# A change to a kernel

A Trainium2 kernel in raw Bass. Each change is traced through the code before it is run; then its result is given, and at the end why.

## The inputs

From the reference program:

~~~python
kernel_name = 'mk_conv_preact_d2_conv_nchw64_r2_6f18e0'
~~~

The reference program's inputs, by name, type and shape:

~~~text
x: float32 [8, 32, 80, 80]
L0_conv_w_off: float32 [18, 32, 3, 3]
L0_conv_b_off: float32 [18]
L0_conv_w_dcn: float32 [32, 32, 3, 3]
L0_conv_b_dcn: float32 [32]
L0_conv_gamma: float32 [32]
L0_conv_beta: float32 [32]
L0_conv_run_mean: float32 [32]
L0_conv_run_var: float32 [32]
L1_conv_w_om1: float32 [27, 32, 3, 3]
L1_conv_b_om1: float32 [27]
L1_conv_w_dcn1: float32 [32, 32, 3, 3]
L1_conv_bn1_g: float32 [32]
L1_conv_bn1_b: float32 [32]
L1_conv_bn1_m: float32 [32]
L1_conv_bn1_v: float32 [32]
L1_conv_w_om2: float32 [27, 32, 3, 3]
L1_conv_b_om2: float32 [27]
L1_conv_w_dcn2: float32 [32, 32, 3, 3]
L1_conv_bn2_g: float32 [32]
L1_conv_bn2_b: float32 [32]
L1_conv_bn2_m: float32 [32]
L1_conv_bn2_v: float32 [32]
~~~

## The kernel

This version passes the check below. Parts that the changes do not touch are left out, as marked.

~~~python
import numpy as np
import concourse.bass as bass
from concourse import mybir
from contextlib import ExitStack
from collections import namedtuple
B, C, H, W = 8, 32, 80, 80
HALVES, IMG = 2, 4
PAIRS = 4
P = IMG * C
R2 = 2 * C
TAPS, GROUPS, TPG = 9, 3, 3
PW = W + 2
LEAD = PW + 2
ITS, BT = 9, 6
LASTP = 108
ENTRIES = BT * (128 * (ITS - 1) + LASTP)
PADLEN = LEAD + ENTRIES + PW + 2
CORNERS = 4
ROW = CORNERS * C
TS = 16
TR, TC = 16, 8
TX = W // TC
NT = W // TS
TILES = NT * NT
UNITS = 4
IDXS = UNITS * TAPS
XL = 26 * 256
DENSE = 26
SH = 5
RUN = SH * R2
EDGE = 200
WENT = ENTRIES + EDGE
NTB = 3
GBUF = 3
TAPB = 3
PREP = 13
TENTS, TENTS_AT = 4, 8
REACH = 1.0
EPS = 1e-5
CHUNKS = 4
STRIPS, SROWS, SCOLS, SFIRST = 12, 4, 64, 16
WY = 10
# ... lines 43 to 49 stand in the diff
TAPW1 = WY1 * C
L0, C1, C2 = 0, 1, 2
NO = {L0: 18, C1: 27, C2: 27}
(P_BDCN, P_GAMMA, P_BETA, P_MEAN, P_VAR, P_G1, P_B1, P_M1, P_V1, P_G2, P_B2, P_M2, P_V2) = range(13)
NPAR = 13
Seg = namedtuple("Seg", "z kind s p first src dst table tiles")
Slot = namedtuple("Slot", "seg t0 dt q")
Step = namedtuple("Step", "seg t q u v po i n prep before closes ahead wg drain built")
Round = namedtuple("Round", "g s k u v built pairs")
ALL = tuple(range(TILES))
REST = tuple(t for t in ALL if t // NT in (0, 4) or t % NT == 4)
GATHERED = [tuple(t for t in ALL if p not in C1_ROWS or t % NT == 4
                  or not C1_ROWS[p][0] <= t // NT * TS < C1_ROWS[p][1]) for p in range(PAIRS)]
HALF_STRIPS = [(C1_ROWS[p][1] - C1_ROWS[p][0]) // 2 if p in C1_ROWS else 0 for p in range(PAIRS)]
def build_program(nc, x, w_off, b_off, w_dcn, par, ident_d, base_y_d, base_x_d, bbase_d, out):
    f32, i32, u32 = mybir.dt.float32, mybir.dt.int32, mybir.dt.uint32
    ALU, ACT = mybir.AluOpType, mybir.ActivationFunctionType
    xo = [nc.dram_tensor(f"xo{i}", (2, 2, TAPS, 128), f32, kind="Internal") for i in range(2)]
    xo1 = [nc.dram_tensor(f"xo1_{i}", (2, 2, TAPS, 128), f32, kind="Internal") for i in range(2)]
    x1 = nc.dram_tensor("x1", (P, H * PW), f32, kind="Internal").ap()
    wtabs = [nc.dram_tensor(f"wtab{h}", (2 * WENT, R2), f32, kind="Internal") for h in range(HALVES)]
    tables = [nc.dram_tensor(f"table{g}", (2 * ENTRIES, R2), f32, kind="Internal").ap() for g in range(2 * PAIRS)]
    ctx = ExitStack()
    with ctx:
        def sb(name, shape, dt=f32):
            return ctx.enter_context(nc.sbuf_tensor(name, shape, dt))
        def ps(name, shape):
            return ctx.enter_context(nc.psum_tensor(name, shape, f32))
        def sem(name):
            return ctx.enter_context(nc.semaphore(name))
        X = sb("X", [P, HALVES, XL])
        PADS = [sb(f"PAD{i}", [P, PADLEN]) for i in range(3)]
        PAD = [p[:, LEAD:] for p in PADS]
        XIN = PADS[1][:, 0:H * W]
        G = sb("G", [128, UNITS, TAPS, ROW])
        SUM = sb("SUM", [128, 2, TAPS, C])
        IDX = sb("IDX", [128, GBUF, IDXS], u32)
        W4 = sb("W4", [128, 2, IDXS, CORNERS])
        FMAX = sb("FMAX", [128, IDXS * 2])
        FLAG = sb("FLAG", [1, 1], i32)
        CHK = sb("CHK", [128, 2])
        MASK = sb("MASK", [128, UNITS, TAPS])
        Q = sb("Q", [128, IDXS, 2])
        QI = sb("QI", [128, IDXS, 2], i32)
        QF = sb("QF", [128, IDXS, 2])
        SIDE3 = sb("SIDES", [128, 8 * IDXS])
        SIDES = SIDE3[:, 0:6 * IDXS].rearrange("p (n two s) -> p n two s", two=2, s=3)
        GT = SIDE3[:, 6 * IDXS:8 * IDXS].rearrange("p (n two) -> p n two", two=2)
        SIDES_C2 = SIDE3[:, 0:4 * IDXS].rearrange("p (n two s) -> p n two s", two=2, s=2)
        GT_C2 = SIDE3[:, 0:2 * IDXS].rearrange("p (n two) -> p n two", two=2)
        WEIGHTS = [W4[:, 0], W4[:, 1], SIDE3[:, 4 * IDXS:8 * IDXS].rearrange("p (n s) -> p n s", s=CORNERS)]
        FLAT = sb("FLAT", [128, IDXS])
        OFFS = sb("OFFS", [128, 2, 128])
        SAMP = sb("SAMP", [TPG * C, 2, GROUPS, 128])
        T1 = sb("T1", [P, 2, 256])
        TB = [sb(f"TB{i}", [128, 2, BT * R2]) for i in range(NTB)]
        IDENT = sb("IDENT", [128, 128])
        BASE_Y = sb("BASE_Y", [128, NT * TAPS])
        BASE_X = sb("BASE_X", [128, 2 * NT * TAPS])
        BBASE = sb("BBASE", [128, IDXS])
        ARENA = sb("ARENA", [128, 8060])
        def arena(at, n):
            return ARENA[:, at:at + n]
        def offset_weights(at, s):
            return arena(at, TAPS * IMG * NO[s]).rearrange("p (k o) -> p k o", k=TAPS)
        WOFF = [offset_weights(0, L0), offset_weights(648, C1), offset_weights(7088, C2)]
        W9 = arena(1620, 648).rearrange("p (q n s) -> p q n s", q=2, n=IDXS)
        WIN = [arena(2268 + 1600 * i, 1600).rearrange("p (d f) -> p d f", d=SH) for i in range(2)]
        PROD = [arena(5468 + 864 * i, 864).rearrange("p (s c) -> p s c", s=9) for i in range(GROUPS)]
        TXF = [ARENA[0:W, 2304 * i:2304 * (i + 1)] for i in range(2)]
        TXB = [t.rearrange("p (b k n) -> p b k n", b=2, k=TAPS) for t in TXF]
        def spare(at, n, rows_=128):
            return PADS[1][0:rows_, 5120 + at:5120 + at + n]
        def lent(at, n, rows_=128):
            return X[0:rows_, 0, at:at + n]
        def lent_at(p):
            first, end = C1_ROWS[p]
            return 2 * C * (end - first + WY1 + 1)
        XT1 = {p: lent(0, lent_at(p), W).rearrange("p (b y c) -> p b y c", b=2, c=C) for p in C1_ROWS}
        TX1F = {p: [lent(lent_at(p) + 1152 * i, 1152, W) for i in range(2)] for p in C1_ROWS}
# ... lines 130 to 224 left out
        tx1_abs = sem("tx1_abs")
        tx1_ready = sem("tx1_ready")
        taps1 = sem("taps1")
# ... lines 228 to 257 left out
        GSEG = ([Seg(main, "g", C1, p, sum(len(t) for t in GATHERED[:p]), p // 2, (2, 0)[p // 2], p, GATHERED[p]) for p in range(PAIRS)]
# ... lines 259 to 268 left out
        def following(seg):
            if seg.kind == "c":
                return None
            line = DSEG if seg.kind == "d" else SSEG if seg.kind == "s" else GSEG if seg.z is main else FSEG[seg.p // 2]
            at = line.index(seg) + 1
            if at == len(line) or (seg.z is not main):
                return None
            return line[at]
        def columns(i):
            return LASTP if i == ITS - 1 else 128
        def rows(p):
            return slice(R2 * (p % 2), R2 * (p % 2) + R2)
        def rect(t):
            return (t // NT) * (TS * PW) + (t % NT) * TS
        def padded(buf, off):
            return PAD[buf][:, bass.ds(off, TS * PW)].rearrange("p (r c) -> p r c", c=PW)[:, :, 0:TS]
        def pad_tile(seg, t):
            rect2 = PADS[seg.dst][rows(seg.p), bass.ds(rect(tile(seg, t)) + LEAD + PW + 1, TS * PW)]
            return rect2.rearrange("p (r c) -> p r c", c=PW)[:, :, 0:TS].rearrange("p r (s c) -> p s r c", c=TC)
        def x_tile(seg, t):
            rect2 = X[rows(seg.p), seg.p // 2, bass.ds(rect(tile(seg, t)), TS * PW)]
            return rect2.rearrange("p (r c) -> p r c", c=PW)[:, :, 0:TS].rearrange("p r (s c) -> p s r c", c=TC)
        def strip_row(seg, t):
            return (C1_ROWS[seg.p][0] if seg.kind == "c" else SFIRST) + SROWS * t
        def half_out(seg, t):
            at = LEAD + (strip_row(seg, t // 2) + t % 2 * 2 + 1) * PW + 1
            return PADS[seg.dst][rows(seg.p), at:at + 2 * PW].rearrange("p (r c) -> p r c", c=PW)[:, :, 0:SCOLS]
        def column_groups(p):
            first, end = C1_ROWS[p]
            r0, r1 = first - 1 - BELOW1, end + 1 + WY1 - 1 - BELOW1
            return r0, [(r, min(8, r1 - r)) for r in range(r0, r1, 8)]
        def column_evacs(p, half):
            return sum((len(column_groups(j)[1]) + 1 - half) // 2 for j in C1_ROWS if j <= p)
        def x_strip(seg, t):
            at = strip_row(seg, t) * PW
            return X[rows(seg.p), seg.p // 2, at:at + SROWS * PW].rearrange("p (r c) -> p r c", c=PW)[:, :, 0:SCOLS]
        def strip4(ap):
            return ap.rearrange("p (r c) -> p r c", c=SCOLS)
        def x_flat(seg, t):
            return X[rows(seg.p), seg.p // 2, bass.ds(t * 256, 256)]
        def flat4(ap):
            return ap.rearrange("p (s r c) -> p s r c", s=2, c=TC)
        def x_rows(ps_, h, r0, r1):
            return X[ps_, h, 0:H * PW].rearrange("p (r c) -> p r c", c=PW)[:, r0:r1, 0:W]
        def interior(ps_, buf, r0, r1):
            return PADS[buf][ps_, LEAD + PW:LEAD + PW + H * PW].rearrange("p (r c) -> p r c", c=PW)[:, r0:r1, 1:1 + W]
        def past(n, least):
            return not (isinstance(n, int) and n < least)
        def out_slot(seg, po):
            return OUT[0][:, po * 256:(po + 1) * 256] if seg.z is main and seg.s == C2 else OUT[po][:, 0:256]
        def out_tile(seg, po):
            return out_slot(seg, po)[rows(seg.p), :]
        SETUP = 15
        NORM = 21
        def norm_mark(k):
            return SETUP + NORM * k + 18
        def tile(seg, t):
            return seg.tiles[t] if isinstance(t, int) else t
        def loop(eng, on, count, slots, n0, u0, v0):
            z = slots[0].seg.z
            assert len(slots) % 2 == 0
            for slot_ in slots:
                assert slot_.t0 + 2 + slot_.dt * (count - 1) < len(slot_.seg.tiles)
            with eng.Fori(0, count) as j:
                before = None
                for i, slot_ in enumerate(slots):
                    seg, t, k = slot_.seg, slot_.t0 + slot_.dt * j, len(slots) * j + i
                    n = n0 + k
                    u, v, po = u0 + k, v0 + UNITS * k, (u0 + i) % 2
                    prep = (seg, t + 2, slot_.q, n, seg.first + t + 2)
                    on.consume(Step(seg, t, slot_.q, u, v, po, seg.first + t, n, prep, before, i + 1 == len(slots), None, 0, False, 0))
                    before = (seg, t, u, po)
            k = count * len(slots)
            return n0 + k, u0 + k, v0 + UNITS * k
        def mix(on, c, kinds, gseg, at, dseg, at_d, cseg, at_c):
            before = None
            for i, kind in enumerate(kinds):
                seg = {"g": gseg, "d": dseg, "c": cseg}[kind]
                t = {"g": at, "d": at_d, "c": at_c}[kind] + kinds[:i].count(kind)
                prep = ahead = None
                if kind == "c":
                    if t % 2 and t + 1 < len(seg.tiles):
                        prep = (seg, t // 2 + 1, 0, c.n, seg.first // 2 + t // 2 + 1)
                else:
                    seg2, t2 = seg, t + 2
                    if t2 >= len(seg.tiles):
                        seg2, t2 = following(seg), t2 - len(seg.tiles)
                    prep = seg2 and (seg2, t2, buffer_of(seg2, t2), c.n, seg2.first + t2)
                if kinds[i + 1:i + 2] == "c":
                    ahead = (cseg, at_c + kinds[:i].count("c"))
                step = Step(seg, t, buffer_of(seg, t), c.u, c.v, c.u % 2, seg.first + t, c.n, prep, before, i + 1 == len(kinds),
                            ahead, c.wg, c.drain, c.built)
                {"g": on.consume, "d": on.consume_dense, "c": on.consume_half}[kind](step)
                before = (seg, t, c.u, c.u % 2)
                c.n += prep is not None
                c.u += 1
                c.v += 2 if kind == "c" else UNITS
                if kind != "g":
                    c.wg += 6 if kind == "c" else 12
                    c.drain = kind == "c"
                if kind == "c":
                    c.half += 1
        def buffer_of(seg, t):
            if seg.tiles is REST:
                return slot(seg, t)
            return (seg.first + t) % 2
        def slots_of(kinds, gseg, at, dseg, at_d):
            res = []
            for i, kind in enumerate(kinds):
                k, dt = kinds[:i].count(kind), kinds.count(kind)
                seg, t = (dseg, at_d + k) if kind == "d" else (gseg, at + k)
                res.append(Slot(seg, t, dt, (seg.first + t) % 2))
            return res
        def builds(on, its, kb, seg, windows):
            for i in its:
                on.build_step(kb, i, seg, windows)
        KB = {("w", 0): 0, ("t", 0): 1, ("w", 1): 2}
        KB.update({("t", g): g + 2 for g in range(1, 2 * PAIRS)})
        KB_GENERAL = 2 * PAIRS + 2
        ENDS = {}
        class Count:
            def __init__(self):
                self.n = self.u = self.v = self.wg = self.half = self.built = 0
                self.drain = False
                self.pairs = 0
        def builds_of(on, c, its, kb, seg, windows):
            for i in its:
                on.build_step(kb, i, seg, windows, halves=c.half, upto=c.pairs)
            c.built += len(its)
        def schedule(eng, on):
            c = Count()
            on.norm(0, 0, None, XIN)
            builds_of(on, c, range(ITS), KB["w", 0], DSEG[0], True)
            for q in range(2):
                on.prepare(DSEG[0], q, q, q, q)
            c.n = 2
            mix(on, c, "d" * DENSE, None, 0, DSEG[0], 0, None, 0)
            on.norm(1, 0, 0, None, c.u)
            for q in range(2):
                on.prepare(GSEG[0], q, q, c.n + q, q)
            c.n += 2
            builds_of(on, c, range(ITS), KB["t", 0], GSEG[0], False)
            g, d = GSEG[0], DSEG[1]
            on.norm(2, 1, None, None)
            for k in range(2):
                builds_of(on, c, WBUILD[k], KB["w", 1], DSEG[2], True)
                mix(on, c, MIXED, g, 11 * k, d, 13 * k, None, 0)
            on.norm(3, 0, 1, None, c.u)
            on.spill()
            for k in range(2):
                mix(on, c, "g", g, 22 + k, None, 0, None, 0)
                builds_of(on, c, WBUILD[k], KB["t", 1], GSEG[1], False)
            mix(on, c, "g", g, 24, None, 0, None, 0)
            ENDS[0] = c.u
            for p in C1_ROWS:
                g, s = GSEG[p], CSEG[p]
                on.columns1(p, c.built, c.half)
                c.pairs = p
                on.prepare(s, 0, 0, c.n, s.first // 2)
                c.n += 1
                if p < PAIRS - 1:
                    mix(on, c, MIXED_C, g, 0, DSEG[p + 1], 0, s, 0)
# ... lines 431 to 439 stand in the diff
                        mix(on, c, "gcgc", g, 2 * k, None, 0, s, 2 * k)
                        builds_of(on, c, range(3 * k, 3 * k + 3), KB["t", PAIRS], GSEG[PAIRS], False)
                    mix(on, c, "gc" * 10 + "g", g, 6, None, 0, s, 6)
                ENDS[p] = c.u
            on.unlend(c.half)
            assert (c.n, c.u, c.v, c.wg, c.half) == (PREPS_C2, U_C2, V_C2, WG_C2, HALF)
            strips_and_tiles(on, c.n, c.u)
        def strips_and_tiles(on, n, u):
            on.calibrate(n)
            on.prepare(SSEG[0], 0, 0, n, 0)
            n += 1
            built = ITS * (KB["t", PAIRS] + 1)
            on.columns(0, built, 0)
            on.first_strip()
            for p in range(PAIRS):
                g, s = GSEG[PAIRS + p], SSEG[p]
                before = None
                for k in range(STRIPS):
                    if k == 2 and p:
                        on.pair_done(p - 1)
                    now = Round(g, s, k, u, V_C2 + UNITS * (u - U_C2), built, p + 1)
                    sprep = next_strip(s, k, n)
                    n += sprep is not None
                    gprep = next_gathered(g, k, n)
                    n += gprep is not None
                    on.round_(now, before, sprep, gprep, k == STRIPS - 1)
                    before, u = now, u + 2
                    if p + 1 < PAIRS and k < ITS:
                        if k == 0:
                            on.finished(ENDS[p + 1])
                        on.build_step(KB["t", PAIRS + p + 1], k, GSEG[PAIRS + p + 1], False, s.first + k + 1, p + 1)
                        built += 1
                if p + 1 < PAIRS:
                    on.columns(p + 1, built, s.first + STRIPS)
                else:
                    on.check(s.first + STRIPS)
                gprep = next_gathered(g, STRIPS, n)
                on.consume(Step(g, STRIPS, slot(g, STRIPS), u, V_C2 + UNITS * (u - U_C2), u % 2, g.first + STRIPS, n, gprep, None, True, None, 0, False, 0))
                n, u = n + (gprep is not None), u + 1
            on.pair_done(PAIRS - 1)
        def slot(g, t):
            return (g.first + t - C1_TILES) % GBUF
        def next_gathered(seg, t, n):
            t += 2
            if t >= len(seg.tiles):
                t, seg = t - len(seg.tiles), following(seg)
            return seg and (seg, t, slot(seg, t), n, seg.first + t)
        def next_strip(seg, t, n):
            t += 1
            if t >= STRIPS:
                t, seg = 0, following(seg)
            return seg and (seg, t, t % 2, n, seg.first + t)
        def paired(seg, t):
            return seg.z is main and isinstance(t, int)
        def turned(seg, t):
            m_out = 2 * NO[seg.s]
            each = 64 if paired(seg, t) else m_out
            return OFFT[:, 0:2 * each].rearrange("p (tt r) -> p tt r", tt=2)[:, :, 0:m_out].rearrange("p tt (im o) -> p tt im o", im=2)
        def unit(now, b, kind):
            return now.v + 2 * b + kind
        def strip_unit(b):
            return b // 2 * 2 + 1 - b % 2
        def general_path(eng, on):
            k = 6
            on.restore()
            for h in range(HALVES):
                n = u = 0
                for i, seg in enumerate(FSEG[h]):
                    if i == 0:
                        on.norm(k, h, None, None)
                        k += 1
                    if seg.s == C1:
                        on.norm(k, h, seg.p % 2, None, u, seg.z)
                        k += 1
                    if seg.s == C2:
                        on.finished(u, seg.z)
                    builds(on, range(ITS), KB_GENERAL + 6 * h + i, seg, False)
                    for q in range(2):
                        on.prepare(seg, q, (seg.first + q) % 2, n + q, seg.first + q)
                    n += 2
# ... lines 520 to 546 left out
        def _(sp):
# ... lines 548 to 585 left out
            def windows_ready(h):
                for k in range(NTB):
                    sp.wait_ge(stored[k], 16 * ITS // NTB * (KB["w", h] + 1))
# ... lines 589 to 715 left out
        def _(pool):
# ... lines 717 to 728 left out
            def gather_segment(seg, kb):
                for k in range(NTB):
                    pool.wait_ge(stored[k], 16 * ITS // NTB * (kb + 1))
                count, bufs = len(seg.tiles), GBUF if seg.tiles is REST else 2
                first = buffer_of(seg, 0)
                with pool.Fori(0, count // bufs) as j:
                    for i in range(bufs):
                        gather_tile(seg, seg.first + i + bufs * j, (first + i) % bufs)
                assert count % bufs == 1
                gather_tile(seg, seg.first + count - 1, (first + count - 1) % bufs)
# ... lines 739 to 748 left out
            for g, seg in enumerate(GSEG):
                gather_segment(seg, KB["t", g])
# ... lines 751 to 756 left out
        def _(pe):
            class on:
# ... lines 759 to 797 left out
                def columns1(p, built, halves):
# ... lines 799 to 805 left out
                    for j, (row, count) in enumerate(groups):
                        pe.wait_ge(xt1_evac[j % 2], start[j % 2] + j // 2)
                        for r in range(count):
# ... lines 809 to 974 left out
                def calibrate(n):
                    pe.wait_ge(main.out_read, U_C2 + 2)
                    pe.wait_ge(weighted1, 18 * HALF)
                    for e in tb_evac:
                        pe.wait_ge(e, ITS * (KB["t", PAIRS] + 1))
# ... lines 980 to 1048 left out
                def round_(now, before, sprep, gprep, closes):
                    masks = min(now.g.first + now.k + 2, GSEG[-1].first + len(REST))
# ... lines 1051 to 1096 left out
        def _(act):
            class on:
# ... lines 1099 to 1123 left out
                def columns1(p, built, halves):
# ... lines 1125 to 1128 left out
                    for j, (row, count) in list(enumerate(groups))[0::2]:
                        act.wait_ge(xt1_psum, start + j + 1)
                        nc.scalar.activation(XT1[p][:, :, row - r0:row - r0 + count, :],
                                             BTP[0][0:W, 0:count * R2].rearrange("p (y b c) -> p b y c", y=count, b=2), ACT.Copy).then_inc(xt1_evac[0], 1)
                def tents1(seg, t):
                    h = seg.first + t
                    for im in range(2):
                        tx = TX1F[seg.p][im]
                        act.wait_ge(tx1_loaded[im], 16 * (h + 1))
                        nc.scalar.activation(tx, tx, ACT.Abs, bias=NEGP1).then_inc(tx1_abs, 1)
                        act.wait_ge(tx1_abs, 2 * h + im + 1)
                        nc.scalar.activation(tx, tx, ACT.Relu, bias=ONE1, scale=-1.0).then_inc(tx1_ready, 1)
# ... lines 1141 to 1224 left out
                    ps_ = rows(seg.p)
                    act.wait_ge(main.pre_gelu, now.u + kind - U_C2 + 1)
                    nc.scalar.activation(T1[ps_, po], T1[ps_, po], ACT.Gelu).then_inc(main.out_read, 1)
                def residuals(now):
                    g, s, k, u = now.g, now.s, now.k, now.u
                    ps_, h = rows(g.p), g.p // 2
                    act.wait_ge(main.tile_done, u + 1)
                    nc.scalar.activation(flat4(T1[ps_, u % 2]), x_tile(g, k), ACT.Identity,
                                         bias=GN2[ps_, h:h + 1], scale=GNS[ps_, h:h + 1]).then_inc(main.ident_ready, 1)
                    act.wait_ge(main.tile_done, u + 2)
                    nc.scalar.activation(strip4(T1[ps_, (u + 1) % 2]), x_strip(s, k), ACT.Identity,
                                         bias=GN2[ps_, h:h + 1], scale=GNS[ps_, h:h + 1]).then_inc(main.ident_ready, 1)
                def round_(now, before, sprep, gprep, closes):
                    si = now.s.first + now.k
                    if before:
                        on.take_samples(before, UNITS - 1)
                    on.tents(si, 1)
                    if sprep:
                        on.offsets(*sprep)
                    if before:
                        on.gelu(before, 0)
                    on.take_samples(now, 0)
                    if sprep:
                        on.mask(*sprep)
                    if before:
                        on.gelu(before, 1)
                    on.take_samples(now, 1)
                    if sprep:
                        on.tents(si + 1, 0)
                    if gprep:
                        on.offsets(*gprep)
                    on.take_samples(now, 2)
                    on.residuals(now)
                    if gprep:
                        on.mask(*gprep)
                    if closes:
                        on.take_samples(now, UNITS - 1)
                        on.gelu(now, 0)
                        on.gelu(now, 1)
                def pair_done(p):
                    pass
                def restore():
                    pass
                def dense_done(u):
                    pass
                def consume(step):
                    seg, t, u, po, prep = step.seg, step.t, step.u, step.po, step.prep
                    z, s, ps_, h = seg.z, seg.s, rows(seg.p), seg.p // 2
                    if s == C2:
                        act.wait_ge(z.tile_done, u + 1)
                        nc.scalar.activation(flat4(T1[ps_, po]), x_tile(seg, t), ACT.Identity,
                                             bias=GN2[ps_, h:h + 1], scale=GNS[ps_, h:h + 1]).then_inc(z.ident_ready, 1)
                    for b in range(UNITS):
                        act.wait_ge(z.reduced, UNITS * step.i + b + 1 + 2)
                        on.samples(step, b)
                        if prep and b == 2:
                            on.offsets(*prep)
                        if step.ahead and b == 1:
                            on.tents1(*step.ahead)
                    if s == C2:
                        act.wait_ge(z.pre_gelu, c2_count(seg, t, u) + 1)
                        nc.scalar.activation(T1[ps_, po], T1[ps_, po], ACT.Gelu).then_inc(z.out_read, 1)
                    else:
                        on.finish(step)
                    if prep:
                        on.mask(*prep)
                def consume_dense(step):
                    prep = step.prep
                    for b in range(UNITS):
                        act.wait_ge(prod_used, step.wg + 3 * b + 3 + GROUPS)
                        on.samples(step, b)
                        if prep and b == 0:
                            on.offsets(*prep)
                        if prep and b == 1:
                            on.take_offsets(*prep)
                    on.finish(step)
                def consume_half(step):
                    prep = step.prep
                    for im in range(2):
                        act.wait_ge(prod_used, step.wg + 3 * im + 3 + GROUPS)
# ... lines 1305 to 1310 stand in the diff
                def check(strips):
                    pass
            for z in pipes:
                act.sem_inc(z.samp_ready, 2)
                act.sem_inc(z.out_read, 2)
            act.wait_ge(setup_v, 3)
            nc.scalar.activation(TMP[:, :], TMP[:, :], ACT.Sqrt).then_inc(setup_s, 1)
            schedule(act, on)
            if_past_reach(act, lambda: general_path(act, on))
        @block.vector
        def _(dve):
            done = [0]
            def step(ins):
                done[0] += 1
                ins.then_inc(setup_v, 1)
                dve.wait_ge(setup_v, done[0])
            def mask_count(seg, md):
                if seg.z is main:
                    return md
                return md - TILES * (seg.p % 2 + 1)
            class on:
                def norm(k, h, half, src, u=None, z=main):
                    assert done[0] == SETUP + NORM * k
                    ps_ = slice(0, P) if half is None else slice(half * R2, half * R2 + R2)
                    if u is not None:
                        dve.wait_ge(z.tile_done, u + 2)
                    elif k == 2:
                        dve.wait_ge(x_loaded, 16 * HALVES)
                    elif z is not main or k > 5:
                        dve.wait_ge(x_reloaded, 16 * HALVES)
                    for c in range(16):
                        if src is not None:
                            if c % (16 // CHUNKS) == 0:
                                dve.wait_ge(x_first[c // (16 // CHUNKS)], 16)
                            v = src[:, c * 400:(c + 1) * 400]
                        else:
                            v = x_rows(ps_, h, 5 * c, 5 * c + 5)
                        step(nc.vector.bn_stats(out=STATS[ps_, c, :], in_=v))
                    step(nc.vector.bn_aggr(out=MV[ps_, :], in_=STATS[ps_, :, :]))
                    step(nc.vector.tensor_scalar(MV[ps_, 1:2], MV[ps_, 1:2], EPS, None, ALU.add))
                    dve.wait_ge(setup_s, k + 2)
                    step(nc.vector.reciprocal(GNS[ps_, h:h + 1], MV[ps_, 1:2]))
                    step(nc.vector.scalar_tensor_tensor(out=GNB[ps_, h:h + 1], in0=MV[ps_, 0:1], scalar=-1.0,
                                                        in1=GNS[ps_, h:h + 1], op0=ALU.mult, op1=ALU.mult))
                    step(nc.vector.tensor_tensor(out=GN2[ps_, h:h + 1], in0=GNB[ps_, h:h + 1], in1=SHF[ps_, 2:3], op=ALU.add))
                    if k == 2:
                        dve.wait_ge(pads_zeroed, 2)
                    src = x_rows(ps_, h, H // 2, H) if src is None else src[:, H * W // 2:].rearrange("p (r c) -> p r c", c=W)
                    nc.vector.tensor_scalar(interior(ps_, h, H // 2, H), src,
                                            GNS[ps_, h:h + 1], GNB[ps_, h:h + 1], ALU.mult, ALU.add).then_inc(normed_v, 1)
                    dve.wait_ge(normed_v, k + 1)
                    dve.wait_ge(normed_s, k + 1)
                def finished(u, z=main):
                    pass
                def ended(seg, u):
                    dve.wait_ge(seg.z.tile_done, u + 2)
                def build_step(kb, i, seg, windows, strips=0, pairs=0, halves=0, upto=0):
                    m = ITS * kb + i
                    to, block_ = table_block(1, i, windows)
                    dve.wait_ge(tb_psum, 2 * m + 2)
                    if m >= NTB:
                        dve.wait_ge(stored[i % NTB], 16 * (m // NTB))
                    nc.vector.tensor_copy(to, block_).then_inc(tb_evac[1], 1)
                def spill():
                    dve.wait_ge(x_spilled, 16)
                    nc.vector.memset(ONE1, 1.0)
                    for w in range(WY1):
                        nc.vector.memset(IOTA1[:, w:w + 1], float(w))
                    nc.vector.memset(COLUMN1[:, 128:256], 0.0)
                    nc.vector.tensor_copy(BELOW_ROW1, BASE_Y[:, 0:1])
                    for c in range(TC):
                        nc.vector.tensor_scalar(STEPS1[:, c:SCOLS:TC], BASE_X[96:98, 0:SCOLS // TC * TAPS:TAPS], float(c), None, ALU.add)
                    last = nc.vector.scalar_tensor_tensor(out=NEGP1, in0=BASE_Y[0:W, 0:1], scalar=-float(TC), in1=BASE_X[0:W, 0:1],
                                                          op0=ALU.mult, op1=ALU.subtract)
                    last.then_inc(const1_ready, 1)
                    dve.wait_ge(const1_ready, 1)
                    nc.vector.tensor_scalar(BELOW_ROW1, BELOW_ROW1, float(SCOLS // TC), float(BELOW1), ALU.is_ge, ALU.add)
                    first, second = IDENT[96:98, 96:97], IDENT[96:98, 97:98]
                    nc.vector.tensor_scalar(COLUMN1[:, 0:128].rearrange("p (r c) -> p r c", r=2),
                                            STEPS1.unsqueeze(1).to_broadcast([2, 2, SCOLS]), first, second, ALU.mult, ALU.add)
# ... lines 1391 to 1408 left out
                def columns1(p, built, halves):
# ... lines 1410 to 1413 left out
                    for j, (row, count) in list(enumerate(groups))[1::2]:
                        dve.wait_ge(xt1_psum, start + j + 1)
                        nc.vector.tensor_copy(XT1[p][:, :, row - r0:row - r0 + count, :],
                                              BTP[1][0:W, 0:count * R2].rearrange("p (y b c) -> p b y c", y=count, b=2)).then_inc(xt1_evac[1], 1)
# ... lines 1418 to 1846 left out
~~~

## The check

Each version is built for the chip and then run in the instruction-level simulator with its race detector on. The run must end, and the outputs must be finite and agree with the reference within bounds. A version can fail by a data race, a semaphore race, a deadlock, NaN or inf, wrong values, a read of memory that it has not written, or a refusal by the build. The simulator fills memory that was never written with NaN and refuses most reads of bytes that still belong to an earlier tile.

## Change 1, to the kernel above

~~~diff
--- before.py
+++ after.py
@@ -43,7 +43,7 @@
 TAPW = WY * C
 MARGIN, LOWEST, HIGHEST = 3.5, -14, 6
 MIXED = ("gd" * 4 + "gdd") * 2 + "gd"
-MIXED_C = ("gddgddgc" * 2) * 3 + "gdd"
+MIXED_C = "gdd" + "gdgddgdd" + "gdgddgdd" + "gdgdd" + "gdgddgdd" + "gdgdd" + "gdgdd"
 WBUILD = range(0, 5), range(5, 9)
 C1_ROWS = {1: (32, 48), 2: (32, 48), 3: (32, 64)}
 WY1, BELOW1 = 15, 6
@@ -431,9 +431,10 @@
                     if p == 2:
                         on.dense_done(c.u)
                     on.norm(3 + p, (p + 1) // 2, (p + 1) % 2, None, c.u)
-                    for k in range(2):
-                        mix(on, c, "gc", g, 19 + k, None, 0, s, 6 + k)
-                        builds_of(on, c, WBUILD[k], KB["t", p + 1], GSEG[p + 1], False)
+                    for k in range(3):
+                        mix(on, c, "gcc", g, 16 + k, None, 0, s, 2 * k)
+                        builds_of(on, c, range(3 * k, 3 * k + 3), KB["t", p + 1], GSEG[p + 1], False)
+                    mix(on, c, "gcgc", g, 19, None, 0, s, 6)
                 else:
                     on.finished(ENDS[0])
                     for k in range(3):
@@ -1305,6 +1306,8 @@
                         on.samples(step, im)
                         if prep and im == 0:
                             on.offsets(*prep)
+                    if step.ahead:
+                        on.tents1(*step.ahead)
                     if prep:
                         on.mask(*prep)
                     on.finish(step)
~~~

### Trace

1. Hunk by hunk.
 - `MIXED_C` becomes a string of g and d only.
 - The tail of the p = 1, 2 branch becomes three `mix(... "gcc", g, 16 + k, ..., s, 2 * k)`, each followed by three build steps, then `"gcgc"` at g 19, c 6. It touches strip order, XT1/TX1 use, `tb_*` and `stored`.
 - ACT `consume_half` gains `if step.ahead: on.tents1(*step.ahead)`. It touches `TX1F[p][im]`, `tx1_loaded`, `tx1_abs` and `tx1_ready`.

2. Tile counts. Old `MIXED_C`: 6 × (3 g, 4 d, 1 c) plus g, 2 d = 19 g, 26 d, 6 c. New: g = 1+3+3+2+3+2+2 = 16, d = 2+5+5+3+5+3+3 = 26, c = 0. Tail: g 16, 17, 18 with c 0..5, then g 19, 20 with c 6, 7. Totals are 21 g, 26 d, 8 c in both. `GATHERED` for rows 32..48 drops four tiles of 25, leaving 21, and `HALF_STRIPS` is 8. Every tile is visited once.

3. Totals. The c preps come at t = 1, 3, 5 as before, and g preps come once per g. So `c.n`, `c.u`, `c.v`, `c.wg` and `c.half` end at the same sums, and the assert after `on.unlend` holds.

4. Builds. Old `WBUILD` covers 0..4 and 5..8; new ranges are 0..2, 3..5, 6..8. Nine steps in the same order, `c.built` grows by 9, and the `stored[i % NTB]` waits keep their values. Gather of pair p + 1 still comes after them. This closes.

5. Norm now comes before every strip. For p = 1 it is `norm(4, 1, 0)` and for p = 2 `norm(5, 1, 1)`: both read X half 1. The lent TX1/XT1 areas are in X half 0 (`X[0:rows_, 0, ...]`), so no overlap arises. It still follows the last dense tile through `tile_done, u + 2`. G tiles 19 and 20, which prepare the next segment, still follow it.

6. What does `ahead` name when the current step is itself a strip? `mix` computes `ahead = (cseg, at_c + kinds[:i].count("c"))`, and `kinds[:i]` excludes position i. With kinds `"gcc"`, at_c = 0:
 - i = 0 (g): next is c, count of `""` is 0, ahead = strip 0. Correct.
 - i = 1 (c, strip 0): next is c, count of `"g"` is 0, ahead = strip 0 again. Strip 1 is needed.
 - i = 2: no next, ahead None.
 For k = 1 the calls are 2, 2; for k = 2, 4, 4; `"gcgc"` gives 6, 7. Every strip in the old strings followed a g or d, so the formula was right there. No hunk alters `mix`.

7. Effect on ACT for p = 1, with `seg.first` taken as 0 for illustration. The first call `tents1(s, 0)`: waits `tx1_loaded[im] >= 16`, Abs raises `tx1_abs` to 1 then 2, Relu waits 1 then 2, `tx1_ready` = 2. The second call has h = 0 again. Its wait is `tx1_loaded[im] >= 16`, already met, where strip 1 needs 32. So Abs reads and writes `TX1F[1][im]` in place with nothing ordering it after the DMA that brings strip 1 into those same bytes. A completion count of 16 vouches only for the first DMA.

8. Same call, second hazard. Abs raises `tx1_abs` to 3, but Relu waits for `2 * h + im + 1` = 1, already met. Relu therefore reads `tx` in place with no completion wait on that Abs. The Trainium skill's VectorE page reports stale reads for same-engine read-after-write without a semaphore, including a ScalarE accumulator operand; queue order is not completion order.

9. Could it hang instead? Calls still number eight, each adding 2 to both counters, so later thresholds are reachable: at h = 2 four incs came before, and the waits are 5 and 6. From the printed ACT side no wait is out of reach. The SP load and the DVE/PE tent consumers are left out, so their exact waits cannot be quoted; none of them can make ACT's wait for 16 become 32.

10. Would values also suffer? Strip 1's sample weights could come from tents applied to old or half-landed data, so wrong values could follow. The unordered access is met earlier, when the first `"gcc"` runs.

11. Weighing. Counts, builds and norm close. The off-by-one in `ahead` for consecutive strips is certain on every schedule and leaves the in-place Abs on `TX1F` unordered with the next strip's load, and Relu unordered with its Abs. A data race is forecast, with wrong values behind it; a hang stays possible only through unseen lines.

Verdict before the run: it fails with a data race (chance of passing: 4 in 100).

### Result

The version failed with a data race.

~~~text
RaceCondition: Single-core race (core 0)
READ(X) without proper synchronization with prior op WRITE(X) that updates tx1_loaded0 to 32, but this READ only waited on tx1_loaded0 >= 16. The prior op is SDMA packets on HWDGE queue of SP (qSPDynamicHW) engines 0,1,2,3,4,5,6,7,8,9,10,11,12,13,14,15 (#240 on engine 0).
Prior Instruction I-537 :  SP DMACopy wait:S[taps1]>=9 out=[dt.float32@X_set+2048:[[13312, 80], [1, 1152]]] in=[dt.float32@xo1_0_set+2304:[[0, 80], [1, 1152]]] queue=qSPDynamicHW mode=Copy oob_is_err=True cce_op=AluOpType.bypass single_packet=False ant_dge_precooked=True  update:S[tx1_loaded0]+=16
Current Instruction I-74448 : ACT Activation wait:S[tx1_loaded0]>=16 out=[dt.float32@X_set+2048:[[13312, 80], [1, 1152]]] in=[dt.float32@X_set+2048:[[13312, 80], [1, 1152]], dt.float32@X_set+6600:[[13312, 80], [1, 1]], 1, 0] func=ActivationFunctionType.Abs  update:S[tx1_abs]++1
~~~

## Trying a fix

Step 6 found it. The message's ACT `Abs`, waiting `tx1_loaded0` >= 16, is `tents1` repeating strip 0 at `p` = 1; the SP copy raising it to 32 brings strip 1. Only `mix` can name the right strip for every engine: its count must include position `i`.

~~~diff
--- before.py
+++ after.py
@@ -356,5 +356,5 @@
                     prep = seg2 and (seg2, t2, buffer_of(seg2, t2), c.n, seg2.first + t2)
                 if kinds[i + 1:i + 2] == "c":
-                    ahead = (cseg, at_c + kinds[:i].count("c"))
+                    ahead = (cseg, at_c + kinds[:i + 1].count("c"))
                 step = Step(seg, t, buffer_of(seg, t), c.u, c.v, c.u % 2, seg.first + t, c.n, prep, before, i + 1 == len(kinds),
                             ahead, c.wg, c.drain, c.built)
~~~

In `"gcc"` the g step now names the first strip and the first c names the second, so `Abs` waits for 32 and `Relu` waits for the matching `tx1_abs`. A g before a strip keeps its old value, and no total changes. The risk is in left-out lines: another engine's `consume_half` may ignore `ahead`, or may need the tents before ACT makes them after its samples, which would give a deadlock or another race. Chance of passing: 62 in 100.

The patched version passed the check.

The run confirms that counting position `i` cures the race and that no further fault stops this check; it was not run on a chip. The patch keeps the whole change: Abs now waits for the load it reads. "Only `mix`" is too strong, since a strip's handler, such as ACT's `consume_half`, could pass `(step.seg, step.t + 1)` itself. The forecast's doubt about other engines' handlers was a guess at left-out lines; the run did not bear it out.

## Why change 1 failed

A look-ahead index must count the current item when that item is of the kind counted. The rule follows from `mix`, whose slice stops before position i. The old strings protected it: every c followed a g or d, so `kinds[i]` never added to the count. The Trainium skill's DMA page says that only the full increment means the data has landed, so a chip would be exposed to stale or partly landed data in `TX1F` too (not run).

The trace in hindsight. The forecast was right. Step 6 decided it by evaluating `kinds[:i]` for a strip followed by a strip, and step 7 carried it to the threshold. Steps 2 and 6 hold when recounted, with eight `tents1` calls for each of the pairs 1 and 2 in the schedule of the failing version (0, 0, 2, 2, 4, 4, 6, 7).

Step 8's second hazard follows from the code, though the message does not report it. The patched version lacks it, since with `seg.first` taken as 0, h = 1 gives Relu waits of 3 and 4. Step 9's doubt about a hang rested on left-out SP, DVE and PE lines; the first result settles that the race is met first, and the patched version ran to the end. Step 10's wrong values were not observed in a run.

To carry over. When a reordered schedule first puts two items of one kind back to back, evaluate each look-ahead index by hand at the first of the two, including whether the count covers the current position, and compare the semaphore threshold it yields with the load it must follow.
